# A change to a kernel

A Trainium2 kernel in raw Bass. Each change is traced through the code before it is run; then its result is given, and at the end why.

## The inputs

From the reference program:

~~~python
kernel_name = 'mk_vit_tower_postln_d4_tok_img1024_r4_d58ed1'
~~~

The reference program's inputs, by name, type and shape:

~~~text
x: float32 [32, 3, 96, 96]
L0_tok_W_lin: float32 [256, 768]
L0_tok_b_lin: float32 [256]
L0_tok_class_token: float32 [1, 1, 256]
L0_tok_position_embeddings: float32 [1, 37, 256]
L0_attn_w_attn: float32 [256, 768]
L0_attn_b_attn: float32 [768]
L0_attn_w_proj: float32 [256, 256]
L0_attn_b_proj: float32 [256]
L0_ffn_w1: float32 [1024, 256]
L0_ffn_b1: float32 [1024]
L0_ffn_w2: float32 [256, 1024]
L0_ffn_b2: float32 [256]
L1_attn_Wq: float32 [256, 512]
L1_attn_Wk: float32 [256, 512]
L1_attn_Wv: float32 [256, 512]
L1_attn_Wa: float32 [256, 512]
L1_attn_ba: float32 [512]
L1_attn_Wo: float32 [512, 256]
L1_attn_gamma: float32 [256]
L1_attn_beta: float32 [256]
L1_ffn_w1: float32 [256, 1024]
L1_ffn_b1: float32 [1024]
L1_ffn_w2: float32 [1024, 256]
L1_ffn_b2: float32 [256]
L2_attn_W_qkv: float32 [768, 256]
L2_attn_b_qkv: float32 [768]
L2_attn_W_o: float32 [256, 256]
L2_attn_b_o: float32 [256]
L2_ffn_router_kernel_DE: float32 [256, 8]
L2_ffn_kernel_gating_EDF: float32 [8, 256, 512]
L2_ffn_kernel_up_EDF: float32 [8, 256, 512]
L2_ffn_kernel_down_EFD: float32 [8, 512, 256]
L3_attn_w_down_q: float32 [128, 256]
L3_attn_w_down_kv: float32 [128, 256]
L3_attn_w_up_q: float32 [1024, 128]
L3_attn_w_up_k: float32 [1024, 128]
L3_attn_w_up_v: float32 [1024, 128]
L3_attn_w_out: float32 [256, 1024]
L3_attn_ln_scale: float32 [256]
L3_attn_ln_bias: float32 [256]
L3_ffn_clip_x: float32 [1]
L3_ffn_clip_down: float32 [1]
L3_ffn_w_gate: float32 [704, 256]
L3_ffn_w_up: float32 [704, 256]
L3_ffn_w_down: float32 [256, 704]
~~~

## The kernel

This version passes the check below. Parts that the changes do not touch are left out, as marked.

~~~python
import concourse.bass as bass
from concourse import mybir
from contextlib import ExitStack
F32 = mybir.dt.float32
F32R = mybir.dt.float32r
BF16 = mybir.dt.bfloat16
I32 = mybir.dt.int32
U32 = mybir.dt.uint32
ALU = mybir.AluOpType
ACT = mybir.ActivationFunctionType
AX = mybir.AxisListType
B, T, D = 32, 37, 256
PER = 3
R = PER * T
NT = -(-B // PER)
KD = D // 128
TOK = NT * R
GROUPS = [(0, 4), (4, 4), (8, 3)]
ROUND = 1.5 * 2.0 ** 23
ROUND64 = 64 * ROUND
LN_EPS = 1e-5
BLOCK, REF = 10, 4
NBLK = -(-T // BLOCK)
LOGIT_FLOOR = -14.0
def after(eng, sem, n):
    if not isinstance(n, int) or n > 0:
        eng.wait_ge(sem, n)
# ... lines 28 to 40 left out
class Core:
    def __init__(self, nc, dram):
        self.nc, self.dram = nc, dram
        sb = nc.alloc_sbuf_tensor
        self.X = sb("X", [128, NT, D], F32)
        self.ident = sb("ident", [128, 128], F32)
        self.identb = sb("identb", [128, 128], BF16)
        self.areas = [sb("weights_even", [128, 6400], F32), sb("weights_odd", [128, 6400], F32)]
        self.vecs = [sb("vectors_even", [128, 1792], F32), sb("vectors_odd", [128, 1792], F32)]
        self.nhalf = sb("minus_half", [128, 8], F32)
        self.eps = sb("ln_eps", [128, 1], F32)
        self.maxima = sb("maxima", [128, 16], F32)
        self.psum = nc.alloc_psum_tensor("psum", [128, 8, 512], F32)
        self.loaded = {}
    def bank(self, n):
        return self.psum[:, n, :]
    def weights(self, stage, parts):
        at, views, loads = [0, 0], {}, []
        for name, rows, n, small in parts:
# ... lines 60 to 66 left out
class Stage:
    def __init__(self, core, stack, name):
        self.nc, self.stack, self.name, self.all = core.nc, stack, name, []
# ... lines 70 to 73 left out
    def sems(self, names):
        return [self.sem(n) for n in names.split()]
# ... lines 76 to 80 left out
    for dst, src in loads:
        sp.dma_start(dst, src).then_inc(sem, 16)
def rstd_on_pool(core, rs, var, reads):
    nc = core.nc
    n = var.shape[0]
    nc.gpsimd.tensor_tensor(rs, var, core.eps[:n, 0:1], ALU.add)
    nc.gpsimd.drain()
    return nc.gpsimd.tensor_tensor(rs, rs, core.nhalf[:n, 0:1], ALU.pow)
def cols(ap, n, w):
    return ap.rearrange("p (n w) -> p n w", n=n, w=w)
# ... lines 91 to 93 left out
        mm = core.nc.tensor.matmul(out, left[a], right[b], start=first and n == 0, stop=last and n == len(passes) - 1)
    return mm
def embed(core, weights, mine, next_loads, next_sem):
    nc, X = core.nc, core.X
    nf = 6
    with ExitStack() as stack:
        st = Stage(core, stack, "embed")
        xp = stack.enter_context(nc.sbuf_tensor("patch_ring", [128, 2, nf, R], F32))
        patches_in, patches_in2, y_ps, y_done = st.sems("patches_in patches_in2 y_ps y_done")
# ... lines 103 to 141 left out
def softmax_attention(core, name, w, mine, next_loads, next_sem, hd, scale, mask_name, latent, ahead=None):
    nc, X = core.nc, core.X
# ... lines 144 to 148 left out
    with ExitStack() as stack:
        st = Stage(core, stack, name)
        sb = lambda n, s, d=F32: stack.enter_context(nc.sbuf_tensor(f"{name}_{n}", s, d))
# ... lines 152 to 155 left out
        V = sb("V", [128, 2, 16, slot])
# ... lines 157 to 162 left out
        stat = sb("stat", [128, 2, 6])
        mv = sb("mv", [128, 2, 2])
        rs = sb("rs", [128, 2, 1])
# ... lines 166 to 192 left out
        with nc.Block() as block:
# ... lines 194 to 337 left out
            def _(dve):
                dve.wait_ge(mine[0], mine[1])
                for j in range(4):
                    last = nc.vector.tensor_copy(mask[:R, j, :], w[mask_name])
                last.then_inc(set_up, 1)
                def body(i, p):
# ... lines 344 to 360 left out
                    def norm():
                        dve.wait_ge(rstd_ready, n + 1)
                        nc.vector.tensor_scalar(X[:R, n, :], z[:R, pn], mv[:R, pn, 0:1], rs[:R, pn],
                                                ALU.subtract, ALU.mult).then_inc(norm_done, 1)
# ... lines 365 to 386 left out
                    def v_out():
                        dve.wait_ge(v_ps, f + 1)
                        after(dve, o_ps, 4 * (f - 1))
                        for odd in range(2):
                            last = nc.vector.tensor_tensor(V[:R, pf, odd::2, odd * hd:(odd + 1) * hd], cols(core.bank(7)[:R, 0:D], 16, hd)[:, odd::2],
# ... lines 392 to 463 left out
            def _(pe):
# ... lines 465 to 470 left out
                def body(i, p):
# ... lines 472 to 534 left out
                    def values(tile, par, k):
# ... lines 536 to 540 left out
                        for j in range(4):
                            if latent:
                                h, at, po, first, last = 4 * k + j, 2 * (k % 2) + j // 2, 64 * (j % 2), True, True
                            else:
                                h, at, po, first, last = 8 * (k // 2) + 2 * j + k % 2, k // 2, 32 * j, k % 2 == 0, k % 2 == 1
# ... lines 546 to 637 left out
def decay_attention(core, w, mine, next_loads, next_sem):
    nc, X = core.nc, core.X
    nh, hd, DI = 8, 64, 512
    RE = R + R % 2
    with ExitStack() as stack:
        st = Stage(core, stack, "L1a")
        sb = lambda n, s, d=F32: stack.enter_context(nc.sbuf_tensor(f"L1a_{n}", s, d))
# ... lines 645 to 652 left out
        V = sb("V", [128, 2, DI])
# ... lines 654 to 663 left out
        stat, mv, rs = sb("stat", [128, 2, 6]), sb("mv", [128, 2, 2]), sb("rs", [128, 2, 1])
# ... lines 665 to 674 left out
        with nc.Block() as block:
# ... lines 676 to 708 left out
            def _(act):
# ... lines 710 to 712 left out
                def body(i, p):
# ... lines 714 to 744 left out
                    if live(i, 1):
# ... lines 746 to 748 left out
                        nc.scalar.activation(k[:R, pf], core.bank(7)[:R, :], ACT.Copy).then_inc(k_done, 1)
# ... lines 750 to 752 left out
                    if live(i, 1):
# ... lines 754 to 759 left out
                        nc.scalar.activation(laT[0][:R, pf], la[:R, pf], ACT.Copy).then_inc(la_high, 1)
                tile_loop(act, body, 4)
            @block.vector
            def _(dve):
# ... lines 764 to 771 left out
                def body(i, p):
                    f, g, t, n = i - 1, i - 2, i - 3, i - 4
                    pf, pg, pt, pn = 1 - p, p, 1 - p, p
                    def scale_keys(c):
# ... lines 776 to 779 left out
                        nc.vector.tensor_tensor(KS[:, c], cols(EK[:, (c + 1) % 2], NBLK, R),
                                                kT[:, c].unsqueeze(1).broadcast_to([128, NBLK, R]), ALU.mult).then_inc(ks_done, 1)
                    def scores_out(u):
                        dve.wait_ge(s_ps, 2 * g + (u + 1))
                        after(dve, oT_ps, g)
                        dve.sem_inc(mask_turn, 1)
                        nc.vector.copy_predicated(PM[:R, u], mask[:R].rearrange("p a b -> p (a b)"),
                                                  core.bank(u)[:R, 0:4 * R]).then_inc(s_done, 1)
                    if live(i, 1):
                        dve.wait_ge(xT_high, f + 1)
                        nc.vector.tensor_tensor(xT[1][:, pf], cols(core.bank(5)[:, 0:KD * R], KD, R), xT[0][:, pf], ALU.subtract).then_inc(xT_low, 1)
# ... lines 791 to 800 left out
                    if isinstance(i, int) and i == 0:
                        for n_, c in enumerate("qkva"):
                            dve.wait_ge(w_high, n_ + 1)
                            nc.vector.tensor_tensor(W[1][:, n_], cols(w[f"L1_w{c}"], KD, DI), W[0][:, n_], ALU.subtract).then_inc(w_low, 1)
                    if live(i, 2):
                        scale_keys(0)
                    if live(i, 4):
                        dve.wait_ge(rstd_ready, n + 1)
                        nc.vector.tensor_scalar(X[:R, n, :], z[:R, pn], mv[:R, pn, 0:1], rs[:R, pn],
                                                ALU.subtract, ALU.mult).then_inc(norm_done, 1)
# ... lines 811 to 821 left out
                    if live(i, 3):
                        dve.wait_ge(y_ps, t + 1)
                        nc.vector.scalar_tensor_tensor(z[:R, pt], X[:R, t, :], 2.0, core.bank(7)[:R, 0:D],
                                                       ALU.mult, ALU.add).then_inc(z_done, 1)
                    if live(i, 2):
                        scale_keys(3)
                    if live(i, 1):
# ... lines 829 to 831 left out
                        nc.vector.tensor_tensor(cols(V[:R, pf], nh, hd), cols(core.bank(6)[:R, :], nh, hd),
                                                n2[:R, pf].unsqueeze(2).broadcast_to([R, nh, hd]), ALU.mult).then_inc(v_done, 1)
# ... lines 834 to 838 left out
                    if live(i, 3):
# ... lines 840 to 842 left out
                        nc.vector.bn_aggr(mv[:R, pt], stat[:R, pt]).then_inc(var_ready, 1)
                    if live(i, 2):
                        scores_out(0)
                    if live(i, 1):
                        dve.wait_ge(la_high, f + 1)
                        nc.vector.tensor_tensor(laT[1][:R, pf], la[:R, pf], laT[0][:R, pf], ALU.subtract).then_inc(la_low, 1)
# ... lines 849 to 852 left out
            def _(pe):
# ... lines 854 to 863 left out
                def body(i, p):
# ... lines 865 to 879 left out
                    def scores(u):
# ... lines 881 to 884 left out
                        for j in range(4):
                            h = 2 * j + u
                            po = hd * u
                            for b in range(NBLK):
                                lo, hi = b * BLOCK, min((b + 1) * BLOCK, T)
                                mm = nc.tensor.matmul(cols(core.bank(u)[:R, j * R:(j + 1) * R], PER, T)[:, :, lo:hi],
                                                      KS[po:po + hd, h // 2, b, :],
                                                      cols(QS[po:po + hd, h // 2, :], PER, T)[:, :, lo:hi], start=True, stop=True)
# ... lines 893 to 927 left out
                    if live(i, 3):
# ... lines 929 to 932 left out
                        mm.then_inc(y_ps, 1)
                    if G:
                        exponents(4)
                    if F:
                        pe.wait_ge(q_done, f + 1)
                        project(core.bank(6), pf, 2).then_inc(v_ps, 1)
                        pe.wait_ge(k_done, f + 1)
                        after(pe, z_done, f - 1)
                        project(core.bank(7), pf, 3).then_inc(a_ps, 1)
                    if G:
                        scores(0)
                        scores(1)
                tile_loop(pe, body, 4)
        st.clear()
def token_stats(core, z, stat, mv):
    nc = core.nc
# ... lines 949 to 974 stand in the diff
        self.stat, self.mv, self.rs = sb("stat", [128, NT, 6]), sb("mv", [128, NT, 2]), sb("rs", [128, NT, 1])
        self.var_ready, self.rstd_ready, self.norm_done = st.sems("var_ready rstd_ready norm_done")
    def stats(self, g):
        t0, k = GROUPS[g]
        nc = self.core.nc
        nc.vector.drain()
        for t in range(t0, t0 + k):
            nc.vector.bn_stats(self.stat[:R, t], self.core.X[:R, t, :])
        nc.vector.drain()
        for t in range(t0, t0 + k):
            last = nc.vector.bn_aggr(self.mv[:R, t], self.stat[:R, t])
        last.then_inc(self.var_ready, 1)
    def norm(self, dve, g):
        t0, k = GROUPS[g]
        dve.wait_ge(self.rstd_ready, g + 1)
        for t in range(t0, t0 + k):
            x = self.core.X[:R, t, :]
            self.core.nc.vector.tensor_scalar(x, x, self.mv[:R, t, 0:1], self.rs[:R, t],
                                              ALU.subtract, ALU.mult).then_inc(self.norm_done, 1)
    def pool_group(self, pool, g):
        nc = self.core.nc
        t0, k = GROUPS[g]
        rs = self.rs[:R, t0:t0 + k, 0]
        pool.wait_ge(self.var_ready, g + 1)
        nc.gpsimd.tensor_tensor(rs, self.mv[:R, t0:t0 + k, 1], self.core.eps[:R].broadcast_to([R, k]), ALU.add)
        pool.drain()
        nc.gpsimd.tensor_tensor(rs, rs, self.core.nhalf[:R, 0:1].broadcast_to([R, k]), ALU.pow).then_inc(self.rstd_ready, 1)
    def pool(self, pool):
        for g in range(len(GROUPS)):
            self.pool_group(pool, g)
AHEAD = NT - 2
def take_maximum(core, out, src):
    return core.nc.vector.tensor_reduce(out, src, AX.X, ALU.max, apply_absolute_value=True)
def maximum_of_x(core, out, first, last):
    return take_maximum(core, out, core.X[:R, first:last].rearrange("p t d -> p (t d)"))
def group_cols(t0, n):
    return slice(t0 * R, (t0 + n) * R)
def pe_transpose_x(core, pe, XT_ps, src, ident, bf, evacuated, ready=None):
    nc = core.nc
    w = R + 1 if bf else R
    for n in range(0, NT, 2):
        b = n // 2
        after(pe, evacuated, b - 3)
        if ready is not None:
            pe.wait_ge(ready, n // 4 + 1)
        bank = core.bank(4 + b % 4)
        if bf:
            bank = bank.bitcast(BF16)
        for t in range(n, min(n + 2, NT)):
            for c in range(KD):
                at = ((t - n) * KD + c) * w
                mm = nc.tensor.transpose(bank[:, at:at + R], src(t, c), ident)
        mm.then_inc(XT_ps, 1)
def act_evacuate_x(core, act, XT_ps, XT, bf, evacuated):
    nc = core.nc
    w = R + 1 if bf else R
    for n in range(0, NT, 2):
# ... lines 1032 to 1034 left out
        bank = core.bank(4 + b % 4)
        if bf:
            bank = bank.bitcast(BF16)
        src = bank[:, 0:m * KD * w].rearrange("p (t c r) -> p t c r", t=m, c=KD, r=w)[:, :, :, 0:R]
        dst = XT[:, :, n * R:(n + m) * R].rearrange("p c (t r) -> p t c r", t=m, r=R)
        nc.scalar.activation(dst, src, ACT.Copy).then_inc(evacuated, 1)
NXB = -(-NT // 2)
XB_OF_GROUP = [-(-(t0 + n) // 2) for t0, n in GROUPS]
def int8_ffn(core, w, mine, next_loads, next_sem):
    nc, X = core.nc, core.X
    nf = 8
    MAX = bass.bass_isa.ReduceOp.max
    with ExitStack() as stack:
        st = Stage(core, stack, "L0f")
        sb = lambda n, s, d=F32: stack.enter_context(nc.sbuf_tensor(f"L0f_{n}", s, d))
        XR = sb("XR", [128, NT, D])
        w1r, w2r = sb("w1r", [128, KD * 1024]), sb("w2r", [128, nf * D])
        XQ = sb("XQ", [128, NT, D], BF16)
        XT = sb("XT", [128, KD, TOK], BF16)
        w1q, w2q = sb("w1q", [128, KD * 1024], BF16), sb("w2q", [128, nf * D], BF16)
        H = sb("H", [128, nf, TOK])
        HQ = sb("HQ", [128, nf, TOK], BF16)
        m, M = sb("m", [128, 4]), sb("M", [128, 4])
        late = sb("late", [128, 1])
        s, inv = sb("s", [128, 4]), sb("inv", [128, 4])
        f = sb("f", [128, 2])
        b1s, b2s = sb("b1s", [128, nf]), sb("b2s", [128, D])
        hm = sb("hm", [128, 3 * nf])
        (max_in, max_out, in_scales, x_scaled, xq_ready, w1_scaled, w1_ready, w2_ready, xt_ps, xt_done, h_ps, h_done, hmax_in,
         hmax_out, inv_ready, b2_ready, biased, h_scaled, hq_done, y_ps, y_done) = st.sems(
            "max_in max_out in_scales x_scaled xq_ready w1_scaled w1_ready w2_ready xt_ps xt_done h_ps h_done hmax_in "
            "hmax_out inv_ready b2_ready biased h_scaled hq_done y_ps y_done")
        tail = GroupNorm(core, st, sb)
        w1q3, w2q3 = cols(w1q[:], KD, 1024), cols(w2q[:], nf, D)
        with nc.Block() as block:
# ... lines 1070 to 1073 left out
            def _(pool):
                pool.wait_ge(max_in, 1)
                nc.gpsimd.partition_all_reduce(M[:, 0:3], m[:, 0:3], 128, MAX).then_inc(max_out, 1)
# ... lines 1077 to 1079 left out
                nc.gpsimd.tensor_scalar(w2q[:], w2r[:], ROUND, None, ALU.subtract).then_inc(w2_ready, 1)
                pool.wait_ge(hmax_in, 1)
                nc.gpsimd.partition_all_reduce(M[:, 3:4], m[:, 3:4], 128, MAX).then_inc(hmax_out, 1)
                pool.wait_ge(b2_ready, 1)
                for t in range(NT):
                    nc.gpsimd.tensor_tensor(X[:R, t, :], X[:R, t, :], b2s[:R], ALU.add).then_inc(biased, 1)
# ... lines 1086 to 1089 left out
            def finish(dve, t):
                dve.wait_ge(y_ps, t + 1)
                dve.wait_ge(biased, t + 1)
                nc.vector.scalar_tensor_tensor(X[:R, t, :], core.bank(t % 2)[:R, 0:D], f[:R, 1:2], X[:R, t, :], ALU.mult, ALU.add).then_inc(y_done, 1)
# ... lines 1094 to 1099 left out
            def _(dve):
# ... lines 1101 to 1106 left out
                nc.vector.tensor_tensor(m[:R, 0:1], late[:R], core.maxima[:R, 0:1], ALU.max).then_inc(max_in, 1)
                dve.wait_ge(max_out, 1)
                nc.vector.tensor_scalar(s[:, 0:3], M[:, 0:3], 1e-6, 1.0 / 127.0, ALU.max, ALU.mult)
                dve.drain()
                nc.vector.reciprocal(inv[:, 0:3], s[:, 0:3]).then_inc(in_scales, 1)
# ... lines 1112 to 1114 left out
                for g, (t0, k) in enumerate(GROUPS):
                    dve.wait_ge(x_scaled, g + 1)
                    nc.vector.tensor_scalar(XQ[:R, t0:t0 + k], XR[:R, t0:t0 + k], ROUND, None, ALU.subtract).then_inc(xq_ready, 1)
                dve.drain()
                dve.wait_ge(w1_scaled, 1)
                nc.vector.tensor_scalar(w1q[:], w1r[:], ROUND, None, ALU.subtract).then_inc(w1_ready, 1)
                n = 0
                for g, (t0, k) in enumerate(GROUPS):
                    for c in range(nf):
                        dve.wait_ge(h_done, n + 1)
# ... lines 1125 to 1127 left out
                nc.vector.tensor_reduce(m[:, 3:4], hm[:], AX.X, ALU.max).then_inc(hmax_in, 1)
                dve.wait_ge(hmax_out, 1)
# ... lines 1130 to 1134 left out
                dve.sem_inc(inv_ready, 1)
                nc.vector.tensor_scalar(b2s[:R], w["L0_b2"], f[:R, 1:2], None, ALU.mult).then_inc(b2_ready, 1)
                for t in range(NT):
                    dve.wait_ge(h_scaled, t + 1)
                    sl = slice(t * R, (t + 1) * R)
                    nc.vector.tensor_scalar(HQ[:, :, sl], H[:, :, sl], ROUND, None, ALU.subtract).then_inc(hq_done, 1)
# ... lines 1141 to 1146 left out
            def _(act):
                act.wait_ge(in_scales, 1)
                for g, (t0, k) in enumerate(GROUPS):
                    nc.scalar.activation(XR[:R, t0:t0 + k], X[:R, t0:t0 + k], ACT.Copy, bias=ROUND, scale=inv[:R, 0:1]).then_inc(x_scaled, 1)
                nc.scalar.activation(w1r[:], w["L0_w1"], ACT.Copy, bias=ROUND, scale=inv[:, 1:2]).then_inc(w1_scaled, 1)
                act_evacuate_x(core, act, xt_ps, XT, True, xt_done)
                n = 0
                for g, (t0, k) in enumerate(GROUPS):
                    for c in range(nf):
                        act.wait_ge(h_ps, n + 1)
                        nc.scalar.activation(H[:, c, group_cols(t0, k)], core.bank(n % 4)[:, 0:k * R], ACT.Gelu,
                                             bias=b1s[:, c:c + 1], scale=f[:, 0:1]).then_inc(h_done, 1)
                        n += 1
                act.wait_ge(inv_ready, 1)
                for t in range(NT):
                    sl = slice(t * R, (t + 1) * R)
                    nc.scalar.activation(H[:, :, sl], H[:, :, sl], ACT.Copy, bias=ROUND, scale=inv[:, 3:4]).then_inc(h_scaled, 1)
            @block.tensor
            def _(pe):
# ... lines 1166 to 1168 left out
                for g, (t0, k) in enumerate(GROUPS):
                    pe.wait_ge(xt_done, XB_OF_GROUP[g])
# ... lines 1171 to 1187 left out
def fixed_point_ffn(core, w, mine, next_loads, next_sem):
    nc, X = core.nc, core.X
    nf = 8
    with ExitStack() as stack:
        st = Stage(core, stack, "L1f")
        sb = lambda n, s, d=F32: stack.enter_context(nc.sbuf_tensor(f"L1f_{n}", s, d))
        XT = sb("XT", [128, KD, TOK])
        H = sb("H", [128, nf, TOK])
# ... lines 1196 to 1205 left out
        tail = GroupNorm(core, st, sb)
        w1, w2 = cols(w["L1_w1"], KD, 1024), cols(w["L1_w2"], nf, D)
        steps = [(g, t0, k, c) for g, (t0, k) in enumerate(GROUPS) for c in range(nf)]
# ... lines 1209 to 1215 left out
        with nc.Block() as block:
# ... lines 1217 to 1235 left out
            def _(act):
                act_evacuate_x(core, act, xt_ps, XT, False, xt_done)
                act.wait_ge(bias_ready, 1)
                for n in range(NS + 3):
                    if n < NS:
# ... lines 1241 to 1243 left out
                        nc.scalar.activation(part(A, n), core.bank(n % 4)[:, 0:k * R], ACT.Identity,
                                             bias=b1s[:, c:c + 1], scale=256.0).then_inc(scaled, 1)
# ... lines 1246 to 1349 left out
def experts_ffn(core, w, mine, next_loads, next_sem):
    nc, X = core.nc, core.X
    NEX, NFC = 8, 4
    WP = KD * 512
    W4 = 4 * R
    EVEN = TOK + TOK % 2
    with ExitStack() as stack:
        st = Stage(core, stack, "L2f")
        sb = lambda n, s, d=F32: stack.enter_context(nc.sbuf_tensor(f"L2f_{n}", s, d))
        XT = [sb("XT_high", [128, KD, EVEN], F32R), sb("XT_low", [128, KD, EVEN], F32R)]
# ... lines 1360 to 1363 left out
        H = [sb("H_high", [128, 2, NFC, W4], F32R), sb("H_low", [128, 2, NFC, W4], F32R)]
# ... lines 1365 to 1377 left out
        tail = GroupNorm(core, st, sb)
# ... lines 1379 to 1389 left out
        with nc.Block() as block:
# ... lines 1391 to 1398 left out
            def _(pool):
                pool.wait_ge(mine[0], mine[1])
                pool.wait_ge(rt_split, 1)
                nc.gpsimd.tensor_tensor(RT[1][:], router, RT[0][:], ALU.subtract).then_inc(rt_split, 1)
                def split(e, u, part):
                    pool.wait_ge(w_high, 3 * e + (part + 1))
                    at = slice(part * WP, (part + 1) * WP)
                    nc.gpsimd.tensor_tensor(EW[1][:, u, part], raw[u][:, at], EW[0][:, u, part], ALU.subtract).then_inc(w_low, 1)
# ... lines 1407 to 1412 left out
            def _(act):
                def split(e, u, part):
# ... lines 1415 to 1417 left out
                    nc.scalar.activation(EW[0][:, u, part], raw[u][:, part * WP:(part + 1) * WP], ACT.Copy).then_inc(w_high, 1)
                act.wait_ge(mine[0], mine[1])
                nc.scalar.activation(RT[0][:], router, ACT.Copy).then_inc(rt_split, 1)
                for n in range(0, NT, 2):
                    act.wait_ge(xt_ps, n // 2 + 1)
                    src, dst = bank_of_x(n)
                    nc.scalar.activation(dst[0], src, ACT.Copy).then_inc(xt_high, 1)
                    if n < 6:
                        split(0, 0, n // 2)
                def body(e, u):
                    for g, (t0, k) in enumerate(GROUPS):
                        for c in range(NFC):
                            m = (3 * e + g) * NFC + c
                            p = c % 2
                            act.wait_ge(gu_ps, m + 1)
                            after(act, prod_done, m - 1)
                            nc.scalar.activation(act_[:, p, 0:k * R], core.bank(p)[:, 0:k * R], ACT.Silu).then_inc(act_done, 1)
# ... lines 1435 to 1444 left out
                def high(m, c, u, g):
                    w_ = GROUPS[g][1] * R
                    act.wait_ge(prod_done, m + 1)
                    nc.scalar.activation(H[0][:, (3 * u + g) % 2, c, 0:w_], prod[:, c, 0:w_], ACT.Copy).then_inc(h_high, 1)
                expert_loop(act, body)
            @block.vector
            def _(dve):
                for half in range(2):
                    nc.vector.memset(XT[half][:, :, TOK:EVEN].bitcast(F32), 0.0)
                for n in range(0, NT, 2):
                    dve.wait_ge(xt_high, n // 2 + 1)
                    src, dst = bank_of_x(n)
                    nc.vector.tensor_tensor(dst[1], src, dst[0], ALU.subtract).then_inc(xt_low, 1)
                def route():
# ... lines 1459 to 1462 left out
                    nc.vector.tensor_tensor(lg[:R], src, col[:R].broadcast_to([R, NT, NEX]), ALU.subtract).then_inc(shifted, 1)
# ... lines 1464 to 1477 left out
                    nc.vector.tensor_tensor(g2[:R], top[:R, :, 0:2], top[:R, :, 0:1].broadcast_to([R, NT, 2]), ALU.subtract).then_inc(top_ready, 1)
# ... lines 1479 to 1493 left out
                def low(m, c, slot, w_):
                    dve.wait_ge(h_high, m + 1)
                    nc.vector.tensor_tensor(H[1][:, slot, c, 0:w_], prod[:, c, 0:w_], H[0][:, slot, c, 0:w_], ALU.subtract).then_inc(h_low, 1)
                def fuse(e, u, g):
# ... lines 1498 to 1500 left out
                    for c in range(NFC):
                        m = n * NFC + c
                        dve.wait_ge(act_done, m + 1)
# ... lines 1504 to 1511 left out
                def gather(e, u, g):
                    t0, k = GROUPS[g]
                    for j in range(k):
# ... lines 1515 to 1517 left out
                        nc.vector.scalar_tensor_tensor(X[:R, t, :], core.bank(4 + j)[:R, 0:D], wcol, X[:R, t, :],
                                                       ALU.mult, ALU.add).then_inc(acc_done, 1)
                def body(e, u):
# ... lines 1521 to 1525 left out
                    last = isinstance(e, int) and e == NEX - 1
# ... lines 1527 to 1535 left out
                    if last:
                        tail.stats(2)
                        tail.norm(dve, 1)
                        tail.norm(dve, 2)
                expert_loop(dve, body)
            @block.tensor
            def _(pe):
                pe.wait_ge(mine[0], mine[1])
                pe_transpose_x(core, pe, xt_ps, lambda t, c: X[:R, t, c * 128:(c + 1) * 128], core.ident[:R, :R], False, xt_low)
                pe.wait_ge(xt_low, NXB)
                pe.wait_ge(rt_split, 2)
                for t in range(NT):
                    for c in range(KD):
                        mm = split_matmul(core, core.bank(7)[:R, t * NEX:(t + 1) * NEX], [x[:, c, t * R:(t + 1) * R] for x in XT],
                                          [r[:, c, :] for r in RT], c == 0, c == KD - 1)
                mm.then_inc(lg_ps, 1)
                def up(e, u, g):
                    t0, k = GROUPS[g]
                    w_ = k * R + k * R % 2
                    for c in range(NFC):
                        m = (3 * e + g) * NFC + c
                        after(pe, prod_done, m - 1)
                        for b, part in ((0, 0), (2, 1)):
                            for kk in range(KD):
                                at = kk * 512 + c * 128
                                mm = split_matmul(core, core.bank(b + c % 2)[:, 0:w_], [x[:, u, part, at:at + 128] for x in EW],
                                                  [x[:, kk, t0 * R:t0 * R + w_] for x in XT], kk == 0, kk == KD - 1)
                        mm.then_inc(gu_ps, 1)
                def down(e, u, g):
                    t0, k = GROUPS[g]
                    slot = (3 * u + g) % 2
                    pe.wait_ge(h_low, (3 * e + (g + 1)) * NFC)
                    for j in range(k):
# ... lines 1569 to 1574 left out
                        for c in range(NFC):
                            mm = split_matmul(core, core.bank(4 + j)[:R, 0:D], [x[:, slot, c, j * R:(j + 1) * R] for x in H],
# ... lines 1577 to 1579 left out
                    pe.sem_inc(dn_all, 1)
# ... lines 1581 to 1584 left out
                    if isinstance(e, int) and e == 0:
                        pe.wait_ge(shifted, 1)
                    down(e, u, 0)
                    up(e, u, 2)
                    down(e, u, 1)
                    down(e, u, 2)
                expert_loop(pe, body)
        st.clear()
def quantised_glu(core, w, mine, out):
    nc, X = core.nc, core.X
    MAX = bass.bass_isa.ReduceOp.max
    I = 704
    CH = [(c * 128, min(128, I - c * 128)) for c in range(-(-I // 128))]
    NC_ = len(CH)
    W4 = 4 * R
# ... lines 1600 to 1606 stand in the diff
        dq = sb("dq", [128, KD, I], BF16)
        gT, uT = sb("gT", [128, KD, NC_ * 128], BF16), sb("uT", [128, KD, NC_ * 128], BF16)
        dT = sb("dT", [128, NC_, D], BF16)
        H = sb("H", [128, NC_, TOK])
        HQ = sb("HQ", [128, NC_, TOK], BF16)
        sg_ = sb("silu", [128, 2, W4])
        m, M = sb("m", [128, 2]), sb("M", [128, 2])
        sig, clip = sb("sig", [128, 2]), sb("clip_e", [128, 2])
        s, inv = sb("s", [128, 2]), sb("inv", [128, 2])
        sw, iw = sb("sw", [128, 2 * NC_ + KD]), sb("iw", [128, 2 * NC_ + KD])
        su = sb("su", [128, 2 * NC_])
        dg = sb("diag", [128, KD, 128])
# ... lines 1619 to 1632 stand in the diff
                for t in range(NT):
                    sp.wait_ge(tail.norm_done, t + 1)
                    if t < NT - 1:
                        sp.dma_start(out[t * R:(t + 1) * R, :], X[:R, t, :]).then_inc(stored, 16)
                    else:
                        skip = NT * PER - B
                        sp.dma_start(out[t * R:, :], X[skip * T:R, t, :]).then_inc(stored, 16)
                sp.wait_ge(stored, 16 * NT)
            @block.gpsimd
            def _(pool):
                pool.wait_ge(max_in, 1)
# ... lines 1644 to 1708 stand in the diff
                nc.vector.tensor_scalar(s[:, 1:2], M[:, 1:2], sig[:, 1:2], 1.0 / 127.0, ALU.mult, ALU.mult)
                dve.drain()
                nc.vector.reciprocal(inv[:, 1:2], s[:, 1:2])
                dve.drain()
                dve.sem_inc(inv_ready, 1)
                dve.wait_ge(row_ps, 1)
                nc.vector.tensor_scalar(rowd[:R], core.bank(7)[:R, 0:D], s[:R, 1:2], None, ALU.mult)
# ... lines 1716 to 1737 stand in the diff
                    if n < NC_:
                        dst, c0 = ((gT, 2 * n) if n < NC_ // 2 else (uT, 2 * n - NC_))
                        d = dst[:, :, c0 * 128:(c0 + 2) * 128].rearrange("p k (c r) -> p c k r", c=2)
                        nc.scalar.activation(d, bank[:, 0:512].rearrange("p (c k r) -> p c k r", c=2, k=KD), ACT.Copy).then_inc(wT_done, 1)
                    else:
                        c0 = 2 * (n - NC_)
                        for c in (c0, c0 + 1):
                            rows = CH[c][1]
                            last = nc.scalar.activation(dT[:rows, c, :], bank[:rows, (c - c0) * D:(c - c0 + 1) * D], ACT.Copy)
# ... lines 1747 to 1764 stand in the diff
                    return nc.tensor.transpose(bank[:src.shape[1], at:at + rows], src, core.identb[:rows, :rows])
                for n in range(NC_ + NC_ // 2):
                    pe.wait_ge(quantised, 1 if n < NC_ // 2 else 2 if n < NC_ else 3)
                    after(pe, wT_done, n - 3)
                    bank = core.bank(n % 4).bitcast(BF16)
                    if n < NC_:
                        src, c0 = ((gq, 2 * n) if n < NC_ // 2 else (uq, 2 * n - NC_))
                        for u in range(2):
                            for k in range(KD):
                                mm = tr(bank, (u * KD + k) * 128, src[:, c0 + u, k * 128:(k + 1) * 128], 128)
                    else:
                        c0 = 2 * (n - NC_)
                        for u in range(2):
                            o, rows = CH[c0 + u]
# ... lines 1779 to 1798 stand in the diff
                for t in range(NT):
                    pe.wait_ge(hq_done, t + 1)
                    after(pe, y_done, t - 1)
                    for c, (o, rows) in enumerate(CH):
                        mm = nc.tensor.matmul(core.bank(t % 2)[:R, 0:D], HQ[:rows, c, t * R:(t + 1) * R], dT[:rows, c, :],
                                              start=c == 0, stop=c == NC_ - 1)
                    mm.then_inc(y_ps, 1)
        st.clear()
PARTS = [
    [("tok_w", 128, 6 * D, 0), ("rowmask", R, 1, 1), ("tok_add", R, D, 1), ("tok_pos", R, D, 1)],
    [("L0_wqkv", 128, KD * 3 * D, 0), ("L0_wo", 128, KD * D, 0), ("L0_bqkv", R, 3 * D, 1), ("L0_bo", R, D, 1), ("mask_causal", R, R, 1)],
    [("L0_w1", 128, KD * 1024, 0), ("L0_w2", 128, 8 * D, 0), ("L0_b1", 128, 8, 1), ("L0_b2", R, D, 1)],
    [(f"L1_w{c}", 128, KD * 512, 0) for c in "qkva"] + [("L1_wo", 128, 4 * D, 0), ("L1_gamma", R, D, 1), ("L1_beta", R, D, 1),
     ("L1_ba", R, 512, 1), ("mask_tri", R, R, 1), ("decay_q", R, R, 1), ("decay_k", R, NBLK * R, 1)],
    [("L1_w1", 128, KD * 1024, 0), ("L1_w2", 128, 8 * D, 0), ("L1_b1", 128, 8, 1), ("L1_b2", R, D, 1)],
    [("L2_wqkv", 128, KD * 3 * D, 0), ("L2_wo", 128, KD * D, 0), ("L2_bqkv", R, 3 * D, 1), ("L2_bo", R, D, 1), ("mask_causal", R, R, 1)],
    [("L2_router", 128, KD * 8, 0), ("expert0", 128, 3 * KD * 512, 0), ("expert1", 128, 3 * KD * 512, 0), ("expert_ids", R, 8, 1)],
    [("L3_wdq", 128, KD * 128, 0), ("L3_wdkv", 128, KD * 128, 0), ("L3_wuq", 128, 1024, 0), ("L3_wuk", 128, 1024, 0),
     ("L3_wuv", 128, 1024, 0), ("L3_wo", 128, 8 * D, 0), ("L3_scale", R, D, 1), ("L3_bias", R, D, 1), ("rope_cos", R, 64, 1),
     ("rope_sin", R, 32, 1), ("rope_nsin", R, 32, 1), ("mask_image", R, R, 1)],
    [("L3_wg", 128, 6 * D, 0), ("L3_wu", 128, 6 * D, 0), ("L3_wd", 128, KD * 704, 0), ("clips", 128, 2, 1)],
]
def tower(nc, dram, out, last_stage=8, first_stage=0):
    core = Core(nc, dict(dram, expert0=dram["experts"][0], expert1=dram["experts"][1]))
    sems = [nc.alloc_semaphore(f"weights_loaded_{n}") for n in range(len(PARTS))]
    ready = [core.weights(n, parts) for n, parts in enumerate(PARTS)]
    mine = [(sems[n], 16 * (len(PARTS[n]) + (n == 0))) for n in range(len(PARTS))]
    for dst, src in ready[0][1] + [(core.ident[:, :], dram["identity"])]:
        nc.sync.dma_start(dst, src).then_inc(sems[0], 16)
    if first_stage:
        n=first_stage
        nc.sync.wait_ge(sems[0],mine[0][1])
        for dst, src in ready[n][1]: nc.sync.dma_start(dst, src).then_inc(sems[n], 16)
        nc.sync.dma_start(core.X[:R], dram["xstart"]).then_inc(sems[0],16)
        nc.gpsimd.memset(core.nhalf[:], -0.5)
        nc.gpsimd.memset(core.eps[:], LN_EPS)
        nc.vector.wait_ge(sems[0],mine[0][1]+16)
        nc.vector.tensor_copy(core.identb[:, :], core.ident[:, :])
        nc.vector.wait_ge(sems[n], mine[n][1])
        nc.vector.drain()
        if n == 2:
            take_maximum(core, core.maxima[:,1:2], ready[2][0]["L0_w1"]); take_maximum(core, core.maxima[:,2:3], ready[2][0]["L0_w2"])
        if n == 8:
            take_maximum(core, core.maxima[:,1:7], cols(ready[8][0]["L3_wg"],6,D)); take_maximum(core, core.maxima[:,7:13], cols(ready[8][0]["L3_wu"],6,D)); take_maximum(core, core.maxima[:,13:15], cols(ready[8][0]["L3_wd"],KD,704))
        maximum_of_x(core, core.maxima[:R,0:1], 0, AHEAD)
# ... lines 1844 to 1846 left out
    M = core.maxima
# ... lines 1848 to 1850 left out
    def nxt(n):
        return (ready[n + 1][1], sems[n + 1]) if n + 1 < len(PARTS) else ([], None)
    run = [
        lambda n: embed(core, w[n], mine[n], *nxt(n)),
        lambda n: softmax_attention(core, "L0", w[n], mine[n], *nxt(n), hd=16, scale=0.25, mask_name="mask_causal", latent=False, ahead=ahead_L0),
# ... lines 1856 to 1858 left out
        lambda n: softmax_attention(core, "L2", w[n], mine[n], *nxt(n), hd=16, scale=0.25, mask_name="mask_causal", latent=False),
        lambda n: experts_ffn(core, w[n], mine[n], *nxt(n)),
        lambda n: softmax_attention(core, "L3", w[n], mine[n], *nxt(n), hd=64, scale=0.125, mask_name="mask_image", latent=True, ahead=ahead_L3),
# ... lines 1862 to 1865 left out
    core.mine = mine
    return core
def layouts(inp):
# ... lines 1869 to 1871 left out
    def row(a, rows=R):
# ... lines 1873 to 1928 left out
    inv = 1.0 / 10000.0 ** (np.arange(0, 64, 2, dtype=np.float32) / 64)
# ... lines 1930 to 1935 left out
def kernel(**inputs):
# ... lines 1937 to 1941 left out
    dram = {n: nc.dram_tensor(n, a.shape, mybir.dt.from_np(a.dtype), kind="ExternalInput").ap() for n, a in arrays.items()}
# ... lines 1943 to 1946 left out
~~~

## The check

Each version is built for the chip and then run in the instruction-level simulator with its race detector on. The run must end, and the outputs must be finite and agree with the reference within bounds. A version can fail by a data race, a semaphore race, a deadlock, NaN or inf, wrong values, a read of memory that it has not written, or a refusal by the build. The simulator fills memory that was never written with NaN and refuses most reads of bytes that still belong to an earlier tile. The race detector takes semaphore waits and drains, with what follows from them, as order. Queue order serves between TensorE's matmuls and transposes, except in the row-tile case below; on another engine it does not order a compute instruction's write after an earlier compute instruction's read, whatever the distance. It also counts as data races, when nothing orders them, two engines on one PSUM bank and 32-partition quadrant, reads included; two matmuls from different row tiles of one tiling mode into one bank and quadrant; and two Pool instructions in which different Q7 cores both read or both write the same 16 partitions, the cores being counted from each operand's start partition. A wait on an engine's compute instruction covers its earlier compute instructions. Most reads of SBUF or PSUM bytes last written under another tensor's name are refused, padding included.

## Change 1, to the kernel above

~~~diff
--- before.py
+++ after.py
@@ -949,26 +949,6 @@
     nc.vector.bn_stats(stat, z)
     nc.vector.drain()
     return nc.vector.bn_aggr(mv, stat)
-class NormTail:
-    def __init__(self, core, st, sb):
-        self.core = core
-        self.z, self.stat, self.mv, self.rs = sb("z", [128, 2, D]), sb("stat", [128, 2, 6]), sb("mv", [128, 2, 2]), sb("rs", [128, 2, 1])
-        self.var_ready, self.rstd_ready, self.norm_done = st.sems("var_ready rstd_ready norm_done")
-    def stats(self, t):
-        p = t % 2
-        token_stats(self.core, self.z[:R, p], self.stat[:R, p], self.mv[:R, p]).then_inc(self.var_ready, 1)
-    def norm(self, dve, t):
-        p = t % 2
-        dve.wait_ge(self.rstd_ready, t + 1)
-        self.core.nc.vector.tensor_scalar(self.core.X[:R, t, :], self.z[:R, p], self.mv[:R, p, 0:1], self.rs[:R, p],
-                                          ALU.subtract, ALU.mult).then_inc(self.norm_done, 1)
-        dve.drain()
-    def pool(self, pool):
-        for t in range(NT):
-            p = t % 2
-            pool.wait_ge(self.var_ready, t + 1)
-            after(pool, self.norm_done, t - 1)
-            rstd_on_pool(self.core, self.rs[:R, p], self.mv[:R, p, 1:2], None).then_inc(self.rstd_ready, 1)
 class GroupNorm:
     def __init__(self, core, st, sb):
         self.core = core
@@ -1600,7 +1580,11 @@
     with ExitStack() as stack:
         st = Stage(core, stack, "L3f")
         sb = lambda n, s, d=F32: stack.enter_context(nc.sbuf_tensor(f"L3f_{n}", s, d))
-        tmp = sb("tmp", [128, NT * D])
+        XR = sb("XR", [128, NT, D])
+        gr, ur = sb("gr", [128, NC_, D]), sb("ur", [128, NC_, D])
+        dr = sb("dr", [128, KD, I])
+        y = sb("y", [128, 2, D])
+        late = sb("late", [128, 1])
         XQ = sb("XQ", [128, NT, D], BF16)
         XT = sb("XT", [128, KD, TOK], BF16)
         gq, uq = sb("gq", [128, NC_, D], BF16), sb("uq", [128, NC_, D], BF16)
@@ -1619,14 +1603,13 @@
         ones = sb("ones", [128, R])
         hm = sb("hm", [128, 3 * NC_])
         rowd = sb("rowd", [128, D])
-        (max_in, max_out, sig_done, quantised, wT_ps, wT_done, row_ps, row_done, xt_ps, xt_done, gu_ps, act_done, h_done,
+        (max_in, max_out, sig_done, w_scales, in_scale, w_scaled, x_scaled, xq_ready, rows_ready, y_sum, x_summed, quantised, wT_ps, wT_done, row_ps, row_done, xt_ps, xt_done, gu_ps, act_done, h_done,
          hmax_in, hmax_out, inv_ready, h_scaled, hq_done, y_ps, y_done, stored) = st.sems(
-            "max_in max_out sig_done quantised wT_ps wT_done row_ps row_done xt_ps xt_done gu_ps act_done h_done "
+            "max_in max_out sig_done w_scales in_scale w_scaled x_scaled xq_ready rows_ready y_sum x_summed quantised wT_ps wT_done row_ps row_done xt_ps xt_done gu_ps act_done h_done "
             "hmax_in hmax_out inv_ready h_scaled hq_done y_ps y_done stored")
-        tail = NormTail(core, st, sb)
+        tail = GroupNorm(core, st, sb)
         wg, wu, wd = cols(w["L3_wg"], NC_, D), cols(w["L3_wu"], NC_, D), cols(w["L3_wd"], KD, I)
         steps = [(g, t0, k, c) for g, (t0, k) in enumerate(GROUPS) for c in range(NC_)]
-        xf = lambda a: a.rearrange("p t d -> p (t d)")
         with nc.Block() as block:
             @block.sync
             def _(sp):
@@ -1644,65 +1627,66 @@
                 nc.gpsimd.partition_all_reduce(M[:, 0:1], m[:, 0:1], 128, MAX).then_inc(max_out, 1)
                 pool.wait_ge(hmax_in, 1)
                 nc.gpsimd.partition_all_reduce(M[:, 1:2], m[:, 1:2], 128, MAX).then_inc(hmax_out, 1)
-                tail.pool(pool)
+                for t in range(NT):
+                    pool.wait_ge(y_sum, t + 1)
+                    nc.gpsimd.tensor_tensor(X[:R, t, :], X[:R, t, :], y[:R, t % 2], ALU.add).then_inc(x_summed, 1)
+                    for g, (t0, k) in enumerate(GROUPS[:2]):
+                        if t == t0 + k:
+                            tail.pool_group(pool, g)
+                tail.pool_group(pool, 2)
             def finish(dve, t):
-                p = t % 2
                 dve.wait_ge(y_ps, t + 1)
-                nc.vector.tensor_tensor(tail.z[:R, p], core.bank(p)[:R, 0:D], rowd[:R], ALU.mult).then_inc(y_done, 1)
-                dve.drain()
-                nc.vector.tensor_tensor(tail.z[:R, p], tail.z[:R, p], X[:R, t, :], ALU.add)
-                dve.drain()
-                tail.stats(t)
-                if t > 0:
-                    tail.norm(dve, t - 1)
+                after(dve, x_summed, t - 1)
+                nc.vector.tensor_tensor(y[:R, t % 2], core.bank(t % 2)[:R, 0:D], rowd[:R], ALU.mult).then_inc(y_sum, 1)
+                for g, (t0, k) in enumerate(GROUPS):
+                    if t == t0 + k - 1:
+                        dve.wait_ge(x_summed, t + 1)
+                        tail.stats(g)
+                    if g and t == t0 + 1:
+                        tail.norm(dve, g - 1)
             @block.vector
             def _(dve):
                 dve.wait_ge(mine[0], mine[1])
                 nc.vector.memset(m[:], 0.0)
-                nc.vector.memset(hm[:], 0.0)
                 nc.vector.memset(ones[:], 1.0)
                 dve.drain()
-                nc.vector.tensor_reduce(m[:R, 0:1], xf(X[:R]), AX.X, ALU.max, apply_absolute_value=True).then_inc(max_in, 1)
-                nc.vector.tensor_reduce(sw[:, 0:NC_], wg, AX.X, ALU.max, apply_absolute_value=True)
-                nc.vector.tensor_reduce(sw[:, NC_:2 * NC_], wu, AX.X, ALU.max, apply_absolute_value=True)
-                nc.vector.tensor_reduce(sw[:, 2 * NC_:], wd, AX.X, ALU.max, apply_absolute_value=True)
+                maximum_of_x(core, late[:R], AHEAD, NT)
+                nc.vector.tensor_scalar(sw[:], core.maxima[:, 1:1 + 2 * NC_ + KD], 1e-30, 1.0 / 127.0, ALU.max, ALU.mult)
                 dve.drain()
-                nc.vector.tensor_scalar(sw[:], sw[:], 1e-30, 1.0 / 127.0, ALU.max, ALU.mult)
-                dve.drain()
-                nc.vector.reciprocal(iw[:], sw[:])
-                dve.drain()
-                for src, dst, a, n, ww in ((wg, gq, 0, NC_, D), (wu, uq, NC_, NC_, D), (wd, dq, 2 * NC_, KD, I)):
-                    tv = cols(tmp[:, 0:n * ww], n, ww)
-                    nc.vector.tensor_tensor(tv, src, iw[:, a:a + n].unsqueeze(2).broadcast_to([128, n, ww]), ALU.mult)
-                    dve.drain()
-                    nc.vector.tensor_scalar(tv, tv, ROUND, ROUND, ALU.add, ALU.subtract)
-                    dve.drain()
-                    nc.vector.tensor_scalar(dst[:], tv, -128.0, 127.0, ALU.max, ALU.min).then_inc(quantised, 1)
-                    dve.drain()
-                for c in range(KD):
-                    nc.vector.tensor_scalar(dg[:, c], core.ident[:], sw[:, 2 * NC_ + c:2 * NC_ + c + 1], None, ALU.mult)
-                dve.drain()
-                dve.sem_inc(quantised, 1)
+                nc.vector.tensor_tensor(m[:R, 0:1], late[:R], core.maxima[:R, 0:1], ALU.max).then_inc(max_in, 1)
+                nc.vector.reciprocal(iw[:], sw[:]).then_inc(w_scales, 1)
                 dve.wait_ge(max_out, 1)
                 dve.wait_ge(sig_done, 1)
                 nc.vector.tensor_scalar(s[:, 0:1], M[:, 0:1], sig[:, 0:1], 1.0 / 127.0, ALU.mult, ALU.mult)
                 dve.drain()
-                nc.vector.reciprocal(inv[:, 0:1], s[:, 0:1])
+                nc.vector.reciprocal(inv[:, 0:1], s[:, 0:1]).then_inc(in_scale, 1)
                 nc.vector.tensor_scalar(su[:], sw[:, 0:2 * NC_], s[:, 0:1], None, ALU.mult)
-                dve.drain()
-                nc.vector.tensor_scalar(tmp[:R], xf(X[:R]), inv[:R, 0:1], -128.0, ALU.mult, ALU.max)
-                dve.drain()
-                nc.vector.tensor_scalar(tmp[:R], tmp[:R], 127.0, ROUND, ALU.min, ALU.add)
-                dve.drain()
-                nc.vector.tensor_scalar(xf(XQ[:R]), tmp[:R], ROUND, None, ALU.subtract).then_inc(quantised, 1)
+                def clip(src, out, mid):
+                    nc.vector.tensor_scalar(mid, src, ROUND, -128.0, ALU.subtract, ALU.max)
+                    dve.drain()
+                    return nc.vector.tensor_scalar(out, mid, 127.0, None, ALU.min)
+                for n, (src, dst) in enumerate(((gr, gq), (ur, uq), (dr, dq))):
+                    dve.wait_ge(w_scaled, n + 1)
+                    clip(src[:], dst[:], dst[:]).then_inc(quantised, 1)
+                    if n == 1:
+                        for g, (t0, k) in enumerate(GROUPS):
+                            dve.wait_ge(x_scaled, g + 1)
+                            clip(XR[:R, t0:t0 + k], XQ[:R, t0:t0 + k], XQ[:R, t0:t0 + k]).then_inc(xq_ready, 1)
+                for c in range(KD):
+                    last = nc.vector.tensor_scalar(dg[:, c], core.ident[:], sw[:, 2 * NC_ + c:2 * NC_ + c + 1], None, ALU.mult)
+                last.then_inc(rows_ready, 1)
+                def magnitude(n):
+                    g, t0, k, c = steps[n]
+                    dve.wait_ge(h_done, n + 1)
+                    take_maximum(core, hm[:, n:n + 1], H[:, c, group_cols(t0, k)])
                 for n, (g, t0, k, c) in enumerate(steps):
-                    o, rows = CH[c]
                     e = slice(0, k * R)
                     dve.wait_ge(act_done, n + 1)
-                    nc.vector.scalar_tensor_tensor(H[:rows, c, group_cols(t0, k)], core.bank(2 + n % 2)[:rows, e],
-                                                   su[:rows, NC_ + c:NC_ + c + 1], sg_[:rows, n % 2, e], ALU.mult, ALU.mult).then_inc(h_done, 1)
-                    dve.drain()
-                    nc.vector.tensor_reduce(hm[:rows, n:n + 1], H[:rows, c, group_cols(t0, k)], AX.X, ALU.max, apply_absolute_value=True)
+                    nc.vector.scalar_tensor_tensor(H[:, c, group_cols(t0, k)], core.bank(2 + n % 2)[:, e],
+                                                   su[:, NC_ + c:NC_ + c + 1], sg_[:, n % 2, e], ALU.mult, ALU.mult).then_inc(h_done, 1)
+                    if n:
+                        magnitude(n - 1)
+                magnitude(len(steps) - 1)
                 dve.drain()
                 nc.vector.tensor_reduce(m[:, 1:2], hm[:], AX.X, ALU.max).then_inc(hmax_in, 1)
                 dve.wait_ge(hmax_out, 1)
@@ -1716,22 +1700,25 @@
                 for t in range(NT):
                     sl = slice(t * R, (t + 1) * R)
                     dve.wait_ge(h_scaled, t + 1)
-                    for lo, hi, rows in ((0, NC_ - 1, 128), (NC_ - 1, NC_, CH[-1][1])):
-                        h = H[:rows, lo:hi, sl]
-                        nc.vector.tensor_scalar(h, h, -128.0, 127.0, ALU.max, ALU.min)
-                    dve.drain()
-                    for lo, hi, rows in ((0, NC_ - 1, 128), (NC_ - 1, NC_, CH[-1][1])):
-                        last = nc.vector.tensor_scalar(HQ[:rows, lo:hi, sl], H[:rows, lo:hi, sl], ROUND, ROUND, ALU.add, ALU.subtract)
-                    last.then_inc(hq_done, 1)
+                    clip(H[:, :, sl], HQ[:, :, sl], HQ[:, :, sl]).then_inc(hq_done, 1)
                     if t >= 2:
                         finish(dve, t - 2)
                 finish(dve, NT - 2)
                 finish(dve, NT - 1)
-                tail.norm(dve, NT - 1)
+                tail.norm(dve, 2)
             @block.scalar
             def _(act):
                 act.wait_ge(mine[0], mine[1])
                 nc.scalar.activation(sig[:], w["clips"], ACT.Sigmoid).then_inc(sig_done, 1)
+                act.wait_ge(w_scales, 1)
+                for src, dst, a, n in ((wg, gr, 0, NC_), (wu, ur, NC_, NC_), (wd, dr, 2 * NC_, KD)):
+                    if src is wd:
+                        act.wait_ge(in_scale, 1)
+                        for g, (t0, k) in enumerate(GROUPS):
+                            nc.scalar.activation(XR[:R, t0:t0 + k], X[:R, t0:t0 + k], ACT.Copy, bias=ROUND, scale=inv[:R, 0:1]).then_inc(x_scaled, 1)
+                    for c in range(n):
+                        last = nc.scalar.activation(dst[:, c], src[:, c], ACT.Copy, bias=ROUND, scale=iw[:, a + c:a + c + 1])
+                    last.then_inc(w_scaled, 1)
                 for n in range(2 * NC_ // 2 + NC_ // 2):
                     act.wait_ge(wT_ps, n + 1)
                     bank = core.bank(n % 4).bitcast(BF16)
@@ -1747,18 +1734,14 @@
                         last.then_inc(wT_done, 1)
                 act_evacuate_x(core, act, xt_ps, XT, True, xt_done)
                 for n, (g, t0, k, c) in enumerate(steps):
-                    o, rows = CH[c]
                     e = slice(0, k * R)
                     act.wait_ge(gu_ps, n + 1)
                     after(act, h_done, n - 1)
-                    nc.scalar.activation(sg_[:rows, n % 2, e], core.bank(n % 2)[:rows, e], ACT.Silu, scale=su[:rows, c:c + 1]).then_inc(act_done, 1)
+                    nc.scalar.activation(sg_[:, n % 2, e], core.bank(n % 2)[:, e], ACT.Silu, scale=su[:, c:c + 1]).then_inc(act_done, 1)
                 act.wait_ge(inv_ready, 1)
                 for t in range(NT):
                     sl = slice(t * R, (t + 1) * R)
-                    for lo, hi, rows in ((0, NC_ - 1, 128), (NC_ - 1, NC_, CH[-1][1])):
-                        h = H[:rows, lo:hi, sl]
-                        last = nc.scalar.activation(h, h, ACT.Copy, scale=inv[:rows, 1:2])
-                    last.then_inc(h_scaled, 1)
+                    nc.scalar.activation(H[:, :, sl], H[:, :, sl], ACT.Copy, bias=ROUND, scale=inv[:, 1:2]).then_inc(h_scaled, 1)
             @block.tensor
             def _(pe):
                 def tr(bank, at, src, rows):
@@ -1779,20 +1762,19 @@
                             for k in range(KD):
                                 mm = tr(bank, u * D + k * 128, dq[:, k, o:o + rows], 128)
                     mm.then_inc(wT_ps, 1)
-                pe.wait_ge(quantised, 5)
-                pe_transpose_x(core, pe, xt_ps, lambda t, c: XQ[:R, t, c * 128:(c + 1) * 128], core.identb[:R, :R], True, xt_done)
+                pe_transpose_x(core, pe, xt_ps, lambda t, c: XQ[:R, t, c * 128:(c + 1) * 128], core.identb[:R, :R], True, xt_done, xq_ready)
                 pe.wait_ge(xt_done, NXB)
+                pe.wait_ge(rows_ready, 1)
                 for c in range(KD):
                     mm = nc.tensor.matmul(core.bank(7)[:R, c * 128:(c + 1) * 128], ones[:, :R], dg[:, c], start=True, stop=True)
                 mm.then_inc(row_ps, 1)
                 pe.wait_ge(wT_done, NC_ + NC_ // 2)
                 for n, (g, t0, k, c) in enumerate(steps):
-                    o, rows = CH[c]
                     e = slice(0, k * R)
                     after(pe, h_done, n - 1)
                     for b, wx in ((0, gT), (2, uT)):
                         for kk in range(KD):
-                            mm = nc.tensor.matmul(core.bank(b + n % 2)[:rows, e], wx[:, kk, o:o + rows], XT[:, kk, group_cols(t0, k)],
+                            mm = nc.tensor.matmul(core.bank(b + n % 2)[:, e], wx[:, kk, c * 128:(c + 1) * 128], XT[:, kk, group_cols(t0, k)],
                                                   start=kk == 0, stop=kk == KD - 1)
                     mm.then_inc(gu_ps, 1)
                 pe.wait_ge(h_done, len(steps))
~~~

### Trace

1. Hunks in order.
 - `NormTail` is deleted.
 - In `quantised_glu`, `tmp` goes; `XR`, `gr`, `ur`, `dr`, `y`, `late` arrive.
 - The semaphore list gains `w_scales in_scale w_scaled x_scaled xq_ready rows_ready y_sum x_summed`; `tail` becomes `GroupNorm`; `xf` goes.
 - Pool now adds `y` to X per tile and calls `pool_group`. `finish` writes `y` from banks 0 and 1. The Vector prologue uses `core.maxima`, `clip`, and `magnitude`; the memset of `hm` goes.
 - The HQ loop uses `clip`; the last norm is `tail.norm(dve, 2)`.
 - ScalarE scales weights and X into the `*r` buffers with bias ROUND; steps use all 128 rows.
 - TensorE waits on `xq_ready`, `rows_ready`; its gate/up matmuls use 128 columns.

2. Space. The persistent tensors are 77,668 bytes per partition (X 11,264, areas 51,200, vecs 14,336, the rest 868). The new stage is about 110,600 (H 29,304, HQ 14,652, gr+ur 12,288, XR 11,264 and smaller ones). The total is near 188,300 against about 212,800 usable, so about 24 KB is spare.

3. Do the maxima columns fit? `core.maxima[:, 1:1 + 2 * NC_ + KD]` is columns 1 to 14, 14 values, matching `sw` of 14. The printed `first_stage` branch fills 1:7, 7:13, 13:15. On the full run `ahead_L3` does this, and its body is left out. `late` covers tiles 9 and 10 and is written by `maximum_of_x`, then a `dve.drain()` precedes its read by `ALU.max` into `m`. The memset of `m` also has a drain before that write.

4. Is `hm` now read unwritten? `steps` has 3 × 6 = 18 entries. `magnitude(n)` writes `hm[:, n:n + 1]` on all 128 partitions, n = 0 to 17, and `hm` has 18 columns. The rows 64 to 127 of chunk 5 of H come from the full-width `gT`, `uT`, whose 768 columns are all written by the transposes of full 128-row sources. Padded weights, if zero, give ROUND, then 0, then H = 0; the layout code is left out, but the earlier version also transposed those rows.

5. Prologue order between ScalarE and VectorE. ScalarE: `sig`, wait `w_scales`, gr, ur, wait `in_scale`, XR ×3, dr. VectorE: `w_scales`, wait `max_out` and `sig_done`, `in_scale`, wait `w_scaled` 1, 2, then `x_scaled` 1 to 3, then `w_scaled` 3. The orders match; nothing waits on a later producer. Inside `clip`, the in-place second pass follows `dve.drain()`, so its read and write of `mid` are ordered. `clip` keeps integers up to 127 exact in BF16.

6. TensorE transposes. `quantised` reaches 3, and the weight transposes wait for 1, 2, 3. For X, `ready` n//4 + 1 gives 1, 1, 2, 2, 3, 3 for n = 0 to 10, so tiles 8 to 10 wait for the third `xq_ready`. Bank 7 for the row matmul follows `pe.wait_ge(xt_done, NXB)`, 6 evacuations. `dg` is covered by `rows_ready`.

7. Step loop. At n = 1 VectorE writes H for step 1, then `magnitude(0)` waits `h_done` 1, which is the completion of step 0's write. At n = 17 the last call waits for 18. Banks are reused behind `after(pe, h_done, n - 1)`, and `sg_` behind the same count on ScalarE. A drain stands before the final reduce of `hm`.

8. Pool and `finish`, the group handshake. At t = 3 VectorE waits `x_summed` 4, supplied by Pool's t = 3 add; `stats(0)` raises `var_ready`. Pool at t = 4 first waits `y_sum` 5, then runs `pool_group(0)`. `norm(0)` comes at t = 5. There is no cycle in this part. Reuse of `y[:, t % 2]` at t waits `x_summed` t − 1, which covers Pool's read of tile t − 2.

9. Bank release for the down projection. The old `finish` had `core.bank(p)[:R, 0:D], rowd[:R], ALU.mult).then_inc(y_done, 1)`. The new line is `core.bank(t % 2)[:R, 0:D], rowd[:R], ALU.mult).then_inc(y_sum, 1)`. The TensorE loop, just below the last hunk and unchanged, still has `pe.wait_ge(hq_done, t + 1)` and `after(pe, y_done, t - 1)`. Does anything else raise `y_done` in this stage? Pool raises `x_summed`; `clip` in the HQ loop raises `hq_done`; ScalarE raises `h_scaled`; the norm raises `norm_done`; the store raises `stored`. No printed line of `quantised_glu` increments `y_done`, and together with the diff the function is printed in full. The increments in `int8_ffn` belong to that stage's own semaphore.

10. Running it. For t = 0 and t = 1 `after` gets −1 and 0, and `n > 0` skips the wait; banks 0 and 1 are filled and `y_ps` becomes 2. For t = 2 `after` issues `wait_ge(y_done, 1)` with the value at 0, and it stays 0. VectorE does `finish(0)` and `finish(1)`, raising `y_sum` to 2, continues clipping tile 4, then `finish(2)` waits `y_ps` 3 for ever. Pool waits `y_sum` 3. The sync queue waits `norm_done` 1, which needs group 0 complete at t = 3. Every engine is stuck.

11. Could a race come earlier? Before t = 2, bank 0 and 1 writes follow `pe.wait_ge(h_done, len(steps))`, which covers ScalarE's and VectorE's step reads, and VectorE reads each only behind `y_ps`. X writes by Pool follow the XR reads by way of the long chain through `hq_done`.

12. Weighing. The missing `y_done` increment is met on every schedule and no earlier printed line breaks. The forecast is a hang at TensorE's third down-projection tile.

Verdict before the run: it deadlocks (chance of passing: 3 in 100).

### Result

The version deadlocked.

~~~text
DeadlockException: Deadlock detected!
simulate(): machine quiescent with 21 timeline(s) still parked — deadlock:
  core 0 I-12479: parked on SemWait { wait: SyncWait { sync_type: semaphore, id: 175, ant_name: Some("L3f_norm_done"), wait_mode: sem_ge_imm, wait_value: Some(1), wait_reg: None }, receive_overhead_ns: 0 }
  core 0 I-12512: parked on SemWait { wait: SyncWait { sync_type: semaphore, id: 197, ant_name: Some("L3f_y_sum"), wait_mode: sem_ge_imm, wait_value: Some(3), wait_reg: None }, receive_overhead_ns: 35 }
  core 0 I-12691: parked on SemWait { wait: SyncWait { sync_type: semaphore, id: 180, ant_name: Some("L3f_y_ps"), wait_mode: sem_ge_imm, wait_value: Some(3), wait_reg: None }, receive_overhead_ns: 11 }
  core 0 I-13098: parked on SemWait { wait: SyncWait { sync_type: semaphore, id: 179, ant_name: Some("L3f_y_done"), wait_mode: sem_ge_imm, wait_value: Some(1), wait_reg: None }, receive_overhead_ns: 29 }
[cut]
~~~

## Trying a fix

Steps 9 and 10 found this: I-13098 is TensorE's wait for `L3f_y_done` 1, which nothing raises. VectorE's `y_ps` 3, Pool's `y_sum` 3 and sync's `norm_done` 1 wait behind it. The bank read now raises `y_sum`, so TensorE must wait on that.

~~~diff
--- before.py
+++ after.py
@@ -1781,5 +1781,5 @@
                 for t in range(NT):
                     pe.wait_ge(hq_done, t + 1)
-                    after(pe, y_done, t - 1)
+                    after(pe, y_sum, t - 1)
                     for c, (o, rows) in enumerate(CH):
                         mm = nc.tensor.matmul(core.bank(t % 2)[:R, 0:D], HQ[:rows, c, t * R:(t + 1) * R], dT[:rows, c, :],
~~~

At tile t, `y_sum` t - 1 proves that VectorE has read bank t % 2 for tile t - 2, and `finish(0)` supplies the first count without needing tile 2. Pool's wait on the same semaphore is unaffected. The group norm handshake also closes for all 11 tiles. What remains is a fault hidden behind the hang, in the new tail or in values that rest on the left-out `ahead_L3`; that risk looks small. Chance of passing: 90 in 100.

The patched version passed the check.

The pass confirms that moving TensorE's wait to `y_sum` ends the hang, and that the rest of the stage, group norm included, raised no second fault in the simulator; the patched version was not run on a chip. The patch cures the fault, restores the guard on banks 0 and 1, and gives up no part of the change. `y_done` stays declared in the stage, with neither a wait nor an increment, which is harmless.

## Why change 1 failed

The rule is that every wait needs an increment able to reach its count; it follows from the code. In the passing kernel the multiply that read the bank raised `y_done` itself, so the wait was met and tile t − 2's bank was read before tile t overwrote it. The Trainium skill's hang guide lists unsatisfiable semaphore waits as a cause of hangs, so a chip would hang too (not run).

The trace in hindsight. The forecast was right. Step 9 decided it by searching for any increment of `y_done`, and step 10's values match the message. Step 10 says more than the printed evidence shows in "Every engine is stuck": the message prints four parked waits, which fit sync, Pool, VectorE and TensorE, while ScalarE's last printed wait, `inv_ready`, is met and its final loop waits on nothing more; the rest of the message is cut. Step 3 on the full run's maxima and step 4 on zero padding rested on left-out lines. That the patched version passes settles both doubts for the simulator, along with the Pool and VectorE handshake of step 8.

To carry over. When a change renames, moves or removes a `then_inc`, such as the one on a consumer that frees a PSUM bank, search every engine's stream for waits on the old semaphore, including loops outside the diff's changed lines. Then check that the increments that remain can reach each count, starting with the first trip on which the wait is not skipped.
